# A change to a kernel

A Trainium2 kernel in raw Bass. Each change is traced through the code before it is run; then its result is given, and at the end why.

## The inputs

From the reference program:

~~~python
kernel_name = 'mk_recurrent_d2_jaxref_r8_2f9d27'
~~~

The reference program's inputs, by name, type and shape:

~~~text
L0_attn_x: float32 [2, 1024, 128]
L0_attn_W_dq: float32 [64, 128]
L0_attn_W_uq: float32 [128, 64]
L0_attn_W_dkv: float32 [64, 128]
L0_attn_W_uk: float32 [128, 64]
L0_attn_W_uv: float32 [128, 64]
L0_attn_W_o: float32 [128, 128]
L0_ffn_w_gate: float32 [352, 128]
L0_ffn_w_up: float32 [352, 128]
L0_ffn_w_down: float32 [128, 352]
L1_attn_Wq: float32 [6, 128, 128]
L1_attn_bq: float32 [6, 128]
L1_attn_Wk: float32 [6, 128, 128]
L1_attn_bk: float32 [6, 128]
L1_attn_Wv: float32 [6, 128, 128]
L1_attn_bv: float32 [6, 128]
L1_attn_Wo: float32 [6, 128, 128]
L1_attn_bo: float32 [6, 128]
L1_attn_g1: float32 [6, 128]
L1_attn_be1: float32 [6, 128]
L1_attn_W1: float32 [6, 128, 512]
L1_attn_b1: float32 [6, 512]
L1_attn_W2: float32 [6, 512, 128]
L1_attn_b2: float32 [6, 128]
L1_attn_g2: float32 [6, 128]
L1_attn_be2: float32 [6, 128]
L1_attn_gf: float32 [128]
L1_attn_bf: float32 [128]
L1_ffn_gate_w: float32 [128, 32]
L1_ffn_shared_gate_w: float32 [128, 256]
L1_ffn_shared_up_w: float32 [128, 256]
L1_ffn_shared_down_w: float32 [256, 128]
L1_ffn_routed_gate_w: float32 [32, 128, 256]
L1_ffn_routed_up_w: float32 [32, 128, 256]
L1_ffn_routed_down_w: float32 [32, 256, 128]
~~~

## The kernel

This version passes the check below. Parts that the changes do not touch are left out, as marked.

~~~python
from contextlib import ExitStack
import concourse.bass as bass
from concourse import mybir
F32 = mybir.dt.float32
BF16 = mybir.dt.bfloat16
U32 = mybir.dt.uint32
I32 = mybir.dt.int32
ALU = mybir.AluOpType
ACT = mybir.ActivationFunctionType
X = mybir.AxisListType.X
P = 128
B, T, C = 2, 1024, 128
# ... lines 13 to 36 left out
def pool_constants(pool, g):
    zeroed = 0
    for t, value in ((g.ident, 0.0), (g.minus_half, -0.5), (g.ones16, 1.0), (g.mask_tok, 0.0), (g.mask_key, 0.0), (g.zeros, 0.0),
# ... lines 40 to 43 left out
    pool.affine_select(out=g.ident, in_=g.ident, compare_op=ALU.not_equal, fill=1.0, base=0,
# ... lines 45 to 63 left out
def dve_masks(dve, g):
    dve.wait_ge(g.s_const, 8)
    dve.tensor_copy(g.ident16, g.ident).then_inc(g.s_mask, 1)
# ... lines 67 to 100 left out
def attention_and_ffn(nc, g, new_sem, x, a, f):
# ... lines 102 to 112 left out
    PIECES = sorted([(at, "w", n) for n, at in enumerate(W_AT)] + [(at, "x", n) for n, at in enumerate(X_AT)])
# ... lines 114 to 165 left out
    out_normed = new_sem("out_normed")
# ... lines 167 to 219 left out
    with ExitStack() as ctx:
# ... lines 221 to 234 left out
        p2 = [ps(f"p2_{i}", [P, 512]) for i in range(2)]
        po = ps("po", [P, 512])
        ptr = ps("ptr", [P, 4, 4, 32])
# ... lines 238 to 258 left out
        pw = [p1[0][:, 0, :], p1[0][:, 1, :], ptr[:, :, :, :].rearrange("p a b c -> p (a b c)")]
        pp = [p1[1][:, 0, :], p1[1][:, 1, :], p1[0][:, 0, :], p1[0][:, 1, :]]
        pt = [p2[0], p2[1]]
        pv = [po[:, :].rearrange("p (n c) -> p n c", c=C), ptr[:, :, :, :].rearrange("p a b c -> p a (b c)")]
# ... lines 263 to 274 left out
        def pe_weights(pe):
            pe.wait_ge(g.s_const, 1)
            pe.wait_ge(w_loaded, 16 * 6)
            for s, (out, lhs, rhs) in enumerate(steps):
# ... lines 279 to 283 left out
                if rhs is None:
                    pe.transpose(o, lhs[:, :], g.ident).then_inc(w_pe, 1)
                else:
                    pe.matmul(o, lhs[:, :], rhs[:, :], start=True, stop=True).then_inc(w_pe, 1)
        def pe_turn_x(pe, b):
# ... lines 289 to 291 left out
            for k in range(4):
                last = pe.transpose(pt[b % 2][:, P * k:P * k + P], g.xn[:, 4 * b + k, :], g.ident)
# ... lines 294 to 406 left out
        def score_bank(i, n):
            if last(i) and n % 4 >= 2:
                return p1[1][:, n % 4 - 2, :]
            return p2[n % 2]
        def pe_turn_xq(pe, n):
            buf = bank_free(pe, ("xt", 0, n))
            pe.wait_ge(q_done, 1 + PIECES.index((X_AT[n], "x", n)))
            for k in range(2):
                last = pe.transpose(buf[:, 0, P * k:P * k + P], g.xn[:, 2 * n + k, :], g.ident)
            last.then_inc(xt_turned, 1)
        def pe_turn_w(pe, n):
            buf = bank_free(pe, ("wt", 0, n))
            pe.wait_ge(q_done, 1 + PIECES.index((W_AT[(2, 3, 5)[n]], "w", (2, 3, 5)[n])))
            if n < 2:
                for k in range(5 * n, (5, 8)[n]):
                    at = WROWS * (k - 5 * n)
                    last = pe.transpose(buf[:, 0, at:at + WROWS], w_gu[:, C * k:C * k + C], g.ident[0:WROWS, 0:WROWS])
            else:
                for c, (lo, w) in enumerate(CHUNKS):
                    last = pe.transpose(buf[0:w, 0, P * c:P * c + P], w_dn[:, lo:lo + w], g.ident)
# ... lines 427 to 434 left out
        def pe_turn_h(pe, t):
            buf = bank_free(pe, ("turn", 0, t))
            pe.wait_ge(h_quant, t + 1)
            for c, (lo, w) in enumerate(CHUNKS):
                last = pe.transpose(buf[0:w, 0, P * c:P * c + P], hid_q[:, t % 2, lo:lo + w], g.ident)
# ... lines 440 to 447 left out
        def pe_params(pe):
            buf = bank_free(pe, ("params", 0, 0))
            pe.wait_ge(g.params_cols_in, 16 * 7)
            pe.transpose(buf[:, 0, 0:10 * LAYERS], g.by_row, g.ident[0:10 * LAYERS, 0:10 * LAYERS]).then_inc(params_turned, 1)
        def pe_units(pe, G, sub):
            for kind, i, n in units_at(G, sub):
                if kind == "max":
                    pe_unit(pe, i, n)
                if kind == "top0":
                    pe_max_half(pe, n)
                if kind == "top":
                    pe_max(pe, i)
                if kind == "wt":
                    pe_turn_w(pe, n)
                if kind == "xt":
                    pe_turn_xq(pe, n)
                if kind == "up":
                    pe_up(pe, n)
                if kind == "turn":
                    pe_turn_h(pe, n)
                if kind == "down":
                    pe_down(pe, n)
                if kind == "params":
                    pe_params(pe)
        def pe_unread(pe, bank, n):
            for _ in range(n):
                pe.matmul(bank, g.ident16, g.ident16.unsqueeze(1).to_broadcast([P, 4, P]), start=True, stop=True)
        def pe_unit(pe, i, u):
            qt, heads = UNITS[u]
            pe_unread(pe, ptr[:, :, :, :].rearrange("p k r m -> p k (r m)"), UNREAD.get((i, u), 0))
            buf = bank_free(pe, ("max", i, u))
            if u == 0:
                after(pe, packed, i, PACKED, 0)
            keys = (qt + 1) * P
            for n, h in enumerate(heads):
                for lo in range(0, keys, 512):
                    w = min(512, keys - lo)
                    bank = n + lo // 512
                    diag = lo + w == keys
                    last = pe.matmul(buf[:, bank, 0:w], q_at(i, h, qt * P, P, KROWS), k_at(i, h, lo, w, KROWS),
                                     start=True, stop=not diag)
                    if diag:
                        last = pe.matmul(buf[:, bank, w - P:w], g.ident16, g.mask_tok16, start=False, stop=True)
            last.then_inc(sc1_ready, 1)
        def pe_max_half(pe, f):
            pe_unread(pe, ptr[:, :, :, :].rearrange("p k r m -> p k (r m)"), 5)
            buf = bank_free(pe, ("top0", 0, f))
            pe.wait_ge(sc1_reduced, (LOW, NU)[f])
            pe.transpose(buf[0:16, 0, 0:P], rowmax[:, f, :, :].rearrange("p r t -> p (r t)"), g.ident).then_inc(max0_turned, 1)
        def pe_max(pe, i):
            buf = bank_free(pe, ("top", i, 0))
            after(pe, sc1_reduced, i, NU, NU)
            pe.transpose(buf[0:32, 0, 0:P], rowmax[:, :, :, :].rearrange("p f r t -> p (f r t)"), g.ident).then_inc(max_turned, 1)
        def pe_scores(pe, i, s, r):
            q, kt = STEPS[s]
            j = max(0, kt - 4 * q)
            n = 4 * s + r
            if not last(i) or n < 2:
                after(pe, exp_done, i, 4 * NS, n - 1)
            elif n < 4:
                released(pe, LAST_USER[1])
            else:
                after(pe, exp_done, i, 4 * NS, n - 3)
            bank = score_bank(i, n)
            done = pe.matmul(bank[:, P * j:512], k_at(i, r, kt * P, P), q_at(i, r, 512 * q + P * j, 512 - P * j),
                             start=True, stop=kt < 4 * q)
            if kt >= 4 * q:
                done = pe.matmul(bank[:, P * j:P * j + P], g.ident16, g.mask_key16, start=False, stop=True)
            done.then_inc(sc2_ready, 1)
        def pe_values(pe, i, s):
            q, kt = STEPS[s]
            j = max(0, kt - 4 * q)
            if s == 0:
                after(pe, v_staged, i, 1, 5)
            if kt == 0:
                after(pe, out_kept, i, 2, q)
            for r in range(4):
                after(pe, exp_done, i, 4 * NS, 4 * s + r + 1)
                last = pe.matmul(po[32 * r:32 * r + 32, P * j:512], v_now[i % 2][:, r, kt, :], probs[:, 4 * (s % 2) + r, P * j:512],
                                 start=kt == 0, stop=kt == 4 * q + 3)
            last.then_inc(pv_done, 1)
        def pe_turn(pe, i, q):
            after(pe, out_kept, i, 2, q + 1)
            after(pe, out_normed, i, 2, q)
            for k in range(4):
# ... lines 533 to 538 stand in the diff
                pe_units(pe, NS * i + s, -1)
                if first(i) and s in (0, 4):
                    pe.wait_ge(max0_row, (16, 32)[s // 4])
                pe_scores(pe, i, s, 0)
                pe_scores(pe, i, s, 1)
                pe_units(pe, NS * i + s, 0)
                if s > 0:
                    pe_values(pe, i, s - 1)
                if s == 4 and not first(i):
                    pe_turn(pe, i - 1, 1)
                if s == 8:
                    pe_turn(pe, i, 0)
                pe_scores(pe, i, s, 2)
                pe_units(pe, NS * i + s, 1)
                pe_scores(pe, i, s, 3)
                pe_units(pe, NS * i + s, 2)
            pe_values(pe, i, NS - 1)
        def act_units(act, G):
            for kind, _, n in units_at(G, 0):
                if kind == "xt":
                    act.wait_ge(xt_turned, n + 1)
                    act.activation(x_qt[:, XQ * n:XQ * n + XQ], bank_of(("xt", 0, n))[:, 0, 0:XQ], ACT.Copy).then_inc(x_staged, 1)
                if kind == "wt":
                    buf = bank_of(("wt", 0, n))
                    act.wait_ge(wt_turned, n + 1)
                    if n < 2:
                        lo, hi = (0, 5 * WROWS, 8 * WROWS)[n:n + 2]
                        act.activation(wt_gu[:, lo:hi], buf[:, 0, 0:hi - lo], ACT.Copy).then_inc(wt_kept, 1)
                    else:
                        act.activation(wt_dn[:, 0:2, :].rearrange("p c n -> p (c n)"), buf[:, 0, 0:2 * P], ACT.Copy)
                        act.activation(wt_dn[0:96, 2, :], buf[0:96, 0, 2 * P:3 * P], ACT.Copy).then_inc(wt_kept, 1)
                if kind == "up":
                    act.wait_ge(gu_ready, n + 1)
                    if n >= 2:
                        act.wait_ge(h_made, n - 1)
                    act.activation(silu[:, n % 2, :], bank_of(("up", 0, n))[:, 0, 0:FF], ACT.Silu).then_inc(silu_done, 1)
                if kind == "turn":
                    buf = bank_of(("turn", 0, n))
                    act.wait_ge(h_turned, n + 1)
                    if n >= 2:
                        act.wait_ge(y_ready, n - 1)
                    act.activation(hid_t[:, n % 2, 0:2, :].rearrange("p c n -> p (c n)"), buf[:, 0, 0:2 * P], ACT.Copy).then_inc(h_kept, 1)
                    act.activation(hid_t[0:96, n % 2, 2, :], buf[0:96, 0, 2 * P:3 * P], ACT.Copy).then_inc(h_kept, 1)
                if kind == "down":
                    act.wait_ge(y_ready, n + 1)
                    act.activation(g.gate[:, C * n:C * n + C], bank_of(("down", 0, n))[:, 0, 0:C], ACT.Copy).then_inc(y_kept, 1)
                if kind == "params":
                    pt_cols = bank_of(("params", 0, 0))[:, 0, 0:10 * LAYERS]
                    act.wait_ge(params_turned, 1)
                    act.activation(g.cols, pt_cols, ACT.Copy)
                    act.activation(g.cols_neg, pt_cols[:, 0:2 * LAYERS], ACT.Copy, scale=-1.0)
                    act.activation(g.cols_up, pt_cols[:, 0:2 * LAYERS], ACT.Identity, bias=g.ones[:, 0:1]).then_inc(params_kept, 1)
            if G in UP_AT[1:]:
                act_silu(act, UP_AT.index(G) - 1)
        def act_silu(act, b):
            here = g.gate[:, 4 * C * b:4 * C * b + 4 * C]
            act.wait_ge(y_kept, 4 * b + 4)
            act.activation(here, here, ACT.Silu).then_inc(y_silu, 1)
        def act_item(act, i):
            for s, (q, kt) in enumerate(STEPS):
                j = max(0, kt - 4 * q)
                for r in range(4):
                    n = 4 * s + r
                    after(act, sc2_ready, i, 4 * NS, n + 1)
                    if r == 0:
                        after(act, pv_done, i, NS, s - 1)
                    act.activation(probs[:, 4 * (s % 2) + r, P * j:512], score_bank(i, n)[:, P * j:512], ACT.Exp).then_inc(exp_done, 1)
                    if r == 1:
                        act_units(act, NS * i + s)
                if s == 0 and not first(i):
                    act_keep(act, i - 1, 1)
                if s == 4:
                    act_keep(act, i, 0)
        def act_keep(act, i, q):
            after(act, pv_done, i, NS, 4 if q == 0 else NS)
            after(act, out_turned, i, 2, q)
            act.activation(out_t[:, :], po[:, :], ACT.Copy).then_inc(out_kept, 1)
        def dve_unit(dve, i, u):
            qt, heads = UNITS[u]
            h, n, keys = heads[0], len(heads), (qt + 1) * P
# ... lines 619 to 659 left out
        def dve_norm(dve, i, q):
            after(dve, out_turned, i, 2, q + 1)
            if q == 1:
                after(dve, out_normed, i, 2, 1)
            else:
                after(dve, out_normed, i, 2, 0)
            dve.reciprocal(rden[:, :, :], ptr[:, :, :, D]).then_inc(out_link, 1)
            after(dve, out_link, i, 2, q + 1)
            for k in range(4):
                last = dve.tensor_tensor(g.attn[:, (i * TB + 4 * q + k) * 32:(i * TB + 4 * q + k + 1) * 32].rearrange("p (r m) -> p r m", m=D),
                                         ptr[:, k, :, 0:D], rden[:, k, :].unsqueeze(2).to_broadcast([P, 4, D]), ALU.mult)
            last.then_inc(out_normed, 1)
# ... lines 672 to 685 left out
        def dve_piece_scale(dve, p):
            _, kind, n = PIECES[p]
# ... lines 688 to 698 left out
        def pool_piece_norm(pool, p):
            _, kind, n = PIECES[p]
# ... lines 701 to 705 left out
        def dve_piece_round(dve, p):
            _, kind, n = PIECES[p]
# ... lines 708 to 715 left out
        def pool_piece_dequant(pool, p):
            _, kind, n = PIECES[p]
# ... lines 718 to 755 left out
        def dve_sum(dve, b):
# ... lines 757 to 761 left out
            after(dve, out_normed, 4 * seq + 3, 2, half + 1)
# ... lines 763 to 777 left out
        def dve_quantise(dve, G, half):
            for p, (at, _, _) in enumerate(PIECES):
# ... lines 780 to 811 left out
        def pool_item(pool, i):
            for s in range(NS):
# ... lines 814 to 816 left out
                for p, (at, _, _) in enumerate(PIECES):
# ... lines 818 to 826 left out
                if G - 1 in SUM_AT:
                    pool_rstd1(pool, SUM_AT.index(G - 1))
        def max_to_pack(sp, i, f, done):
            dst = g.qpack[KROWS:SROWS, i % PACK_RING * 4 * T:(i % PACK_RING + 1) * 4 * T]
            sp.dma_start(dst.rearrange("p (r f n) -> p r f n", r=4, f=2)[:, :, f, :],
                         g.max_dram[2 * i + f].rearrange("p (r t) q -> p r (t q)", r=4)).then_inc(done, 16)
        def sp_max_half(sp, f):
            sp.wait_ge(max0_split, f + 1)
            sp.dma_start(g.max_dram[f].rearrange("p n q -> n p q"), max_part[0:16, :, :]).then_inc(max0_stored, 16)
            sp.wait_ge(max0_stored, 16 * f + 16)
            max_to_pack(sp, 0, f, max0_row)
        def sp_max(sp, i):
            after(sp, max_split, i - 1, 1, 1)
            for f in range(2):
                sp.dma_start(g.max_dram[2 * i + f].rearrange("p n q -> n p q"), max_part[16 * f:16 * f + 16, :, :]).then_inc(max_stored, 16)
            after(sp, max_stored, i - 1, 32, 32)
            for f in range(2):
                max_to_pack(sp, i, f, max_row)
        def pool_stage(pool, i):
            after(pool, pv_done, i, NS, -NS)
            pool.tensor_copy(v_now[i % 2][:, :, :, 0:D].rearrange("p r t m -> p (r t) m"),
                             g.v_aug[:, i * 4 * TB * D:(i + 1) * 4 * TB * D].rearrange("p (a m) -> p a m", m=D)).then_inc(v_staged, 1)
        with nc.Block() as block:
            @block.sync
            def _(sp):
                for b in range(4):
                    sp.dma_start(g.x[:, 4 * b:4 * b + 4, :], x[:, 4 * b:4 * b + 4, :]).then_inc(x_in[b], 16)
                sp.dma_start(w_gu[:, 0:4 * C].rearrange("p (g k) -> p g k", k=C), f.w_gate.rearrange("(g p) k -> p g k", p=WROWS)).then_inc(fw_in, 16)
                sp.dma_start(w_gu[:, 4 * C:8 * C].rearrange("p (g k) -> p g k", k=C), f.w_up.rearrange("(g p) k -> p g k", p=WROWS)).then_inc(fw_in, 16)
                sp.dma_start(w_dn[:, :], f.w_down).then_inc(fw_in, 16)
                sp.wait_ge(g.s_zero, 3)
                sp.dma_start(g.kpack[KROWS:SROWS, :].rearrange("p (r n) -> p r n", n=512),
                             g.ones16.unsqueeze(1).to_broadcast([3, PACK_RING * 4 * T // 512, 512])).then_inc(ones_in, 16)
                sp_stores(sp, 0)
                sp.wait_ge(stored[0], 16 * 6)
                pack(sp, g, 0, packed_first, range(0, 6))
                sp_stores(sp, 1)
                pack(sp, g, 1, packed, range(0, 3))
                sp_max_half(sp, 0)
                pack(sp, g, 1, packed, range(3, 9))
                sp_max_half(sp, 1)
                for i in range(ITEMS):
                    if not first(i):
                        sp_max(sp, i)
                    if i + 2 < ITEMS:
                        if i + 2 == 4:
                            sp.wait_ge(stored[1], 16 * 6)
                        sp.wait_ge(packed, PACKED * (i + 1))
                        after(sp, sc2_ready, i, 4 * NS, (3 - PACK_RING) * 4 * NS)
                        pack(sp, g, i + 2, packed)
                    if i == 2:
                        load_transformer_params(sp, g, f.next)
                    if i == 3:
                        clear_slots(sp, g)
                sp.wait_ge(max0_row, 32)
                sp.wait_ge(max_row, 32 * (ITEMS - 1))
            @block.tensor
            def _(pe):
                pe_weights(pe)
                pe.wait_ge(w_kept, len(steps))
                pe_turn_x(pe, 0)
                pe_turn_x(pe, 1)
                pe_project(pe, 0)
                pe_project(pe, 1)
                pe_turn_x(pe, 2)
                pe_turn_x(pe, 3)
                pe_project(pe, 2)
                pe_project(pe, 3)
                pe.wait_ge(g.s_mask, 3)
                pe_unread(pe, p2[0][:, :].rearrange("p (k n) -> p k n", n=P), 18)
                pe.wait_ge(rest1, 8)
                pe.wait_ge(vkept, NQ)
                pe.wait_ge(packed_first, PACKED - 16 * 6)
                pe.wait_ge(packed_pool, 16 * 6)
                for u in range(LOW):
                    pe_unit(pe, 0, u)
                pe_max_half(pe, 0)
                for u in range(LOW, REST[0][0]):
                    pe_unit(pe, 0, u)
                pe.wait_ge(ones_in, 16)
# ... lines 907 to 912 stand in the diff
                    act.dma_start(t[:, :], src).then_inc(w_loaded, 16)
                act_weights(act)
                act_turned_x(act, 0)
                act_turned_x(act, 1)
                act_parts(act, 0)
                act_values(act, 0)
                act_values(act, 1)
                act_turned_x(act, 2)
                act_turned_x(act, 3)
                act_parts(act, 1)
                act.wait_ge(stored[0], 16 * 6)
                act_values(act, 2)
                act_values(act, 3)
                act.wait_ge(stored[1], 16 * 6)
                for i in range(ITEMS):
                    act_item(act, i)
                act_keep(act, ITEMS - 1, 1)
                act_silu(act, 3)
            @block.vector
            def _(dve):
                dve_stats(dve, 0)
                dve_stats(dve, 1)
                dve_normed(dve, 0)
                dve_normed(dve, 1)
                dve_stats(dve, 2)
                dve_stats(dve, 3)
                dve_parts(dve, 0)
                dve_normed(dve, 2)
                dve_normed(dve, 3)
                dve_parts(dve, 1)
                dve_masks(dve, g)
                for u in range(LOW):
                    dve_unit(dve, 0, u)
                dve_max_half(dve, 0)
                for u in range(LOW, REST[0][0]):
                    dve_unit(dve, 0, u)
                for i in range(ITEMS):
                    dve_item(dve, i)
                dve_norm(dve, ITEMS - 1, 1)
                dve_sum(dve, 3)
                dve_sum_normed(dve, 3)
            @block.gpsimd
            def _(pool):
                pool_constants(pool, g)
                for b in range(4):
                    pool_rstd0(pool, b)
                pool_masks(pool, g)
                for v in v_now:
                    pool.memset(v[:, :, :, D:D + 1], 1.0).then_inc(v_staged, 1)
                    pool.memset(v[:, :, :, D + 1:], 0.0).then_inc(v_staged, 1)
                pool.wait_ge(ones_in, 16)
                pool.wait_ge(stored[0], 16 * 6)
                pack(pool, g, 0, packed_pool, range(6, 9))
                pool.wait_ge(vkept, NQ)
                pool_stage(pool, 0)
                for i in range(ITEMS):
                    pool_item(pool, i)
                pool.memset(g.eps, ATT_EPS)
                pool.wait_ge(g.params_rows_in, 16 * 9)
                pool.tensor_tensor(g.rows[:, 3, :], g.rows[:, 3, :], g.b2_rows, ALU.add)
                pool_rstd1(pool, 3)
LAYERS = 6
DFF = 512
CH = 64
NCH = 512 // CH
ATT_EPS = 1e-6
VAR = 4
DVE_VARS, ACT_VARS, POOL_VARS = [0, 1], [2], [3]
G1, BE1, G2, BE2 = (LAYERS * n for n in range(2, 6))
B1 = LAYERS * 6
def transformer_and_mixture(nc, g, new_sem, a):
    s = Shared()
    s.flip_ready = new_sem("lt_flip_ready")
    s.flip_kept = new_sem("lt_flip_kept")
    s.flip_turned = new_sem("lt_flip_turned")
    s.x_ready = new_sem("lt_x_ready")
    s.xt_ready = new_sem("lt_xt_ready")
    s.wa_in = new_sem("lt_wa_in")
    s.wb1_in = new_sem("lt_wb1_in")
    s.wb2_in = new_sem("lt_wb2_in")
# ... lines 993 to 1016 left out
    s.ln_done = new_sem("lt_ln_done")
    s.rden_done = new_sem("lt_rden_done")
    s.y_done = new_sem("lt_y_done")
# ... lines 1020 to 1092 left out
    with ExitStack() as ctx:
# ... lines 1094 to 1125 left out
        earlier = sb("earlier", [P, P])
# ... lines 1127 to 1147 left out
        pj = [ps("pj0"), ps("pj1")]
        pa = ps("pa", (P, 2, 512))
        pn, pst = ps("pn"), ps("pst")
        pb = [ps("pb0"), ps("pb1")]
        p_gu, p_x, p_d = pj, [pa[:, 0, :], pa[:, 1, :]], [pn, pst]
        def pe_project_q(pe, l, k):
# ... lines 1154 to 1158 left out
            pe.matmul(pj[0][:, :], wq[:, :], x_t[:, k, :], start=True, stop=True).then_inc(s.proj_q, 1)
        def pe_project_k(pe, l, k):
            t = l * 4 + k
            after(pe, s.ln_done, t, 1, 0)
            pe.matmul(pj[1][:, :], wk[:, :], x_t[:, k, :], start=True, stop=True).then_inc(s.proj_k, 1)
        def pe_values(pe, l, k):
            t = l * 4 + k
            after(pe, s.q_done, t, 1, 1)
            for ch in range(NCH):
                for par in range(2):
                    last = pe.matmul(pj[0][64 * par:64 * par + 64, CH * ch:CH * ch + CH], x_t[:, k, CH * ch:CH * ch + CH],
                                     wv[:, :].rearrange("c (q a m) -> c q a m", a=2, m=D)[:, :, par, :], start=True, stop=True)
            last.then_inc(s.v_proj, 1)
        def pe_keys(pe, l, k):
# ... lines 1173 to 1176 left out
            for half in range(2):
                for c in range(4):
                    ch = 4 * half + c
                    last = pe.transpose(pj[half][0:64, P * c:P * c + P], k_t[k % 2][:, CH * ch:CH * ch + CH], g.ident)
                last.then_inc(s.kd_turned, 1)
        def pe_den(pe, l, k):
# ... lines 1183 to 1185 left out
            pe.matmul(pj[1][:, :], g.block_mask, qk_c[:, :], start=True, stop=True).then_inc(s.den_ready, 1)
# ... lines 1187 to 1222 left out
        def pe_update(pe, l, k, ch):
            t = l * 4 + k
            if ch == 0:
                after(pe, s.kd_kept, t, 2, 2)
                after(pe, s.st_kept, t, NCH, 0)
                if HALF(k) == 1:
                    for r in range(4):
                        rows_ = slice(32 * r, 32 * r + 32)
                        pe.matmul(pst[rows_, 0:32], g.ident[rows_, rows_], carry[rows_, SEQ(k), :], start=True, stop=False, skip_group_check=True)
            else:
                after(pe, s.st_kept, t, NCH, ch)
            for r in range(4):
                v = v_st[k % 2][:, ch, r, :, :]
                v = bass.AP(v.tensor, v.offset, [v.ap[0], [32 + 2 * D, 2], [1, 2 * D]])
                last = pe.matmul(pst[32 * r:32 * r + 32, 0:32].rearrange("p (w m) -> p w m", w=2), k_d[k % 2][:, ch, 32 * r:32 * r + 32], v,
                                 start=ch == 0 and HALF(k) == 0, stop=True, skip_group_check=True)
            last.then_inc(s.st_ready, 1)
        def pe_out(pe, l, k):
            t = l * 4 + k
            if k == 0:
                after(pe, s.wb1_in, l, 32, 32)
            after(pe, s.y_done, t, 1, 1)
            after(pe, s.r2_done, t, 1, 0)
            for j in range(4):
                last = pe.matmul(pb[0][:, P * j:P * j + P], y_t[:, P * j:P * j + P], wo[:, :], start=True, stop=True)
            last.then_inc(s.o_ready, 1)
        def pe_turn(pe, l, k, xh_done, bank_free, per, c, done):
            t = l * 4 + k
            after(pe, xh_done, t, 4, 4)
            if bank_free is s.xt_ready:
                pe.wait_ge(s.xt_ready, min(t + 4, 4 * LAYERS))
            else:
                after(pe, bank_free, t, per, c)
            for j in range(4):
                last = pe.transpose(pb[1][:, P * j:P * j + P], xh[:, j, :], g.ident)
            last.then_inc(done, 1)
        def pe_up(pe, l, k, c):
            t = l * 4 + k
            if c == 0:
                after(pe, s.y1t_done, t, 1, 1)
                after(pe, s.r1_done, t, 1, 1)
            if c >= 2:
                after(pe, s.gelu_done, t, 4, c - 1)
            pe.matmul(pb[c % 2][:, :], w1[:, P * c:P * c + P], y1_t[:, :], start=True, stop=True).then_inc(s.h_ready, 1)
        def pe_down(pe, l, k, j):
            t = l * 4 + k
            if j == 0:
                if k == 0:
                    after(pe, s.wb2_in, l, 16, 16)
                after(pe, s.gelu_done, t, 4, 4)
            for c in range(4):
                last = pe.matmul(pb[0][:, P * j:P * j + P], h_t[:, c, P * j:P * j + P], w2[:, c, :], start=c == 0, stop=c == 3)
            if j == 3:
                last.then_inc(s.f_ready, 1)
        flips = [pj[0], pj[1], pn, pst]
        xn_banks = [pa[:, 0, :], pa[:, 1, :], pn, pst]
        def pe_first_flip(pe, k):
            for j in range(4):
                n = TB * SEQ(k) + TB - 1 - (4 * HALF(k) + j)
                last = pe.matmul(flips[k][:, P * j:P * j + P], g.rev, g.xn[:, n, :], start=True, stop=True)
            last.then_inc(s.flip_ready, 1)
        def pe_first_turn(pe, k):
            pe.wait_ge(s.flip_kept, k + 1)
            if k >= 2:
                pe.wait_ge(s.xt_ready, k - 1)
            for j in range(4):
                last = pe.transpose(pb[k % 2][:, P * j:P * j + P], x_tok[:, k, j, :], g.ident)
            last.then_inc(s.flip_turned, 1)
        def pe_route_turn(pe, b):
            if b >= 2:
                pe.wait_ge(s.flip_kept, b + 1)
            for j in range(4):
                last = pe.transpose(xn_banks[b][:, P * j:P * j + P], g.xn[:, 4 * b + j, :], g.ident)
            last.then_inc(r.xn_turned, 1)
        def pe_route_gate(pe, ch):
            if ch == 0:
                pe.wait_ge(r.xn_kept, 4)
                pe.wait_ge(r.small_in, 64)
                pe.wait_ge(s.xt_ready, 3)
            for n in range(4 * ch, 4 * ch + 4):
                last = pe.matmul(pb[0][:, E * n:E * n + E], xn_t[:, P * n:P * n + P], gate_w[:, :], start=True, stop=True)
            if ch == 3:
                last.then_inc(r.logits_ready, 1)
        def pe_route_counts(pe):
            pe.wait_ge(r.one_hot_done, 1)
            pe.wait_ge(r.iota_done, 4)
            one = one_hot[:, :, :].rearrange("p a b -> p (a b)")
            pe.matmul(pb[0][:, :], earlier[:, :], one, start=True, stop=True)
            pe.matmul(pb[1][:, :], g.ones, one, start=True, stop=True).then_inc(r.counts_ready, 1)
        def pe_slot(pe, i1, i2, i3, i4):
# ... lines 1313 to 1318 stand in the diff
                    pe_attend(pe, *i2, ch - 1)
                if i2 and ch < NCH:
                    pe_scores(pe, *i2, ch, 1)
                if i2 and ch > 0:
                    pe_update(pe, *i2, ch - 1)
                if i2 == (0, 0) and ch < 4:
                    pe_route_gate(pe, ch)
                if ch == 0:
                    if i2:
                        pe_den(pe, *i2)
                    if i4:
                        for j in range(4):
                            pe_down(pe, *i4, j)
                    if i1:
                        pe_project_q(pe, *i1)
                if ch == 1 and i3:
                    pe_out(pe, *i3)
                if ch == 2 and i1:
                    pe_project_k(pe, *i1)
                if ch == 3 and i4 and i4[0] < LAYERS - 1:
                    pe_turn(pe, *i4, s.xh2_done, s.gelu_done, 4, 4, s.t2_done)
                if ch == 4 and i1:
                    pe_values(pe, *i1)
                if ch == 5 and i3:
                    pe_turn(pe, *i3, s.xh1_done, s.xt_ready, 1, 4, s.t1_done)
                if ch == 6:
                    if i1:
                        pe_keys(pe, *i1)
                    if i3:
                        pe_up(pe, *i3, 0)
                if ch == 7 and i3:
                    pe_up(pe, *i3, 1)
                if ch == 8 and i2 == (0, 0):
                    pe_route_counts(pe)
                if ch == 8 and i3:
                    pe_up(pe, *i3, 2)
                    pe_up(pe, *i3, 3)
        def act_feature(act, l, k, n):
            t = l * 4 + k
            ready, done = ((s.proj_q, s.q_done), (s.proj_k, s.k_done))[n]
            after(act, ready, t, 1, 1)
            after(act, done, t, 1, 0)
            at = LAYERS * n + l
            act.activation(expo[:, n, :], pj[n][:, :], ACT.Relu, bias=g.cols_neg[:, at:at + 1], scale=-1.0).then_inc(s.relu_done, 1)
            after(act, s.relu_done, t, 2, n + 1)
            act.activation(expo[:, n, :], expo[:, n, :], ACT.Exp, scale=-1.0).then_inc(s.qk_exp, 1)
        def mask_q(eng, op, l, k, v, done):
            after(eng, s.q_done, l * 4 + k, 1, 1)
            after(eng, s.a_ready, l * 4 + k, NCH, -NCH)
            if v in POOL_VARS:
                carry_waits(eng, g.carried)
            last = op(qz[k % 2][:, v, :], q_t[k % 2][:, :], g.var_mask[:, v:v + 1])
            if v in (POOL_VARS[-1], ACT_VARS[-1], DVE_VARS[-1]):
                last.then_inc(done, 1)
        def act_keys(act, l, k):
            t = l * 4 + k
            for half in range(2):
                after(act, s.kd_turned, t, 2, half + 1)
                after(act, s.st_ready, t, NCH, -NCH)
                for par in range(2):
                    last = act.activation(k_d[k % 2][64 * par:64 * par + 64, 4 * half:4 * half + 4, :].rearrange("p c f -> p (c f)"),
                                          pj[half][0:64, :], ACT.Copy)
                last.then_inc(s.kd_kept, 1)
        def act_den(act, l, k):
            t = l * 4 + k
            after(act, s.den_ready, t, 1, 1)
            after(act, s.y_done, t, 1, 0)
            act.activation(r_den[:, :], pj[1][:, :], ACT.Ln, bias=g.eps[:, 0:1]).then_inc(s.ln_done, 1)
            after(act, s.ln_done, t, 1, 1)
            act.activation(r_den[:, :], r_den[:, :], ACT.Exp, scale=-1.0).then_inc(s.rden_done, 1)
        def act_turned(act, l, k, ready, out, gain, shift, done):
            t = l * 4 + k
            after(act, ready, t, 1, 1)
            act.activation(out, pb[1][:, :], ACT.Identity, bias=g.cols[:, shift + l:shift + l + 1], scale=g.cols[:, gain + l:gain + l + 1]).then_inc(done, 1)
        def act_gelu(act, l, k, c):
            t = l * 4 + k
            after(act, s.h_ready, t, 4, c + 1)
            after(act, s.f_ready, t, 1, 0)
            act.activation(h_t[:, c, :], pb[c % 2][:, :], ACT.Gelu, bias=g.cols[:, B1 + 4 * l + c:B1 + 4 * l + c + 1]).then_inc(s.gelu_done, 1)
        def act_first_flip(act, k):
            act.wait_ge(s.flip_ready, k + 1)
            act.activation(x_tok[:, k, :, :].rearrange("p n c -> p (n c)"), flips[k][:, :], ACT.Copy).then_inc(s.flip_kept, 1)
        def act_first_turned(act, k):
            act.wait_ge(s.flip_turned, k + 1)
            act.activation(x_t[:, k, :], pb[k % 2][:, :], ACT.Copy).then_inc(s.xt_ready, 1)
# ... lines 1404 to 1406 left out
        def act_route(act, t):
            if t == 0:
                act.wait_ge(r.counts_ready, 1)
                act.activation(n_earlier[:, :, :].rearrange("p a b -> p (a b)"), pb[0][:, :], ACT.Copy).then_inc(r.counts_kept, 1)
                act.activation(n_tile[:, :, :].rearrange("p a b -> p (a b)"), pb[1][:, :], ACT.Copy).then_inc(r.counts_kept, 1)
# ... lines 1412 to 1418 left out
        def act_slot(act, i1, i2, i3, i4):
            mask = lambda o, i, m: act.activation(o, i, ACT.Copy, scale=m)
            if i2:
                act_den(act, *i2)
# ... lines 1423 to 1425 left out
            if i4 and i4[0] < LAYERS - 1:
# ... lines 1427 to 1436 left out
            if i2:
                act_route(act, 4 * i2[0] + i2[1])
# ... lines 1439 to 1442 left out
        def dve_feature(dve, l, k, n):
# ... lines 1444 to 1447 left out
            at = LAYERS * n + l
            dve.scalar_tensor_tensor(out[k % 2][:, :], pj[n][:, :], g.cols_up[:, at:at + 1], expo[:, n, :], ALU.add, ALU.max).then_inc(done, 1)
        def dve_values(dve, l, k):
# ... lines 1451 to 1458 left out
            for par in range(2):
# ... lines 1460 to 1463 left out
                dve.tensor_tensor(out, four(pj[0]), four(bv_now), ALU.add).then_inc(s.v_kept, 1)
# ... lines 1465 to 1493 left out
        def dve_residual(dve, l, k, ready, residual_ready, residual, r_done, used, c):
# ... lines 1495 to 1498 left out
            dve.tensor_tensor(res[:, :, :].rearrange("p n c -> p (n c)"), pb[0][:, :], residual, ALU.add).then_inc(r_done, 1)
# ... lines 1500 to 1519 left out
        def dve_out_norm(dve, l, k):
            turned = 0 if l * 4 + k <= 4 * LAYERS - 4 else 4 * LAYERS - 4 - (l * 4 + k)
# ... lines 1522 to 1534 left out
        def dve_route_top(dve, ch):
            wide = [P, NT, E]
            logit = pb[0][:, :].rearrange("p (n e) -> p n e", e=E)
# ... lines 1538 to 1588 left out
        def dve_slot(dve, i1, i2, i3, i4):
            mask = lambda o, i, m: dve.tensor_scalar(o, i, m, None, ALU.mult)
            for ch in range(NCH + 1):
                if i2 and ch < NCH:
                    dve_chunk(dve, *i2, ch)
                if i2 and ch > 0:
                    dve_state(dve, *i2, ch - 1)
                if i2:
                    dve_route(dve, 4 * i2[0] + i2[1], ch)
# ... lines 1598 to 1632 left out
            if i2:
                dve_attended(dve, *i2)
# ... lines 1635 to 1671 left out
        def pool_slot(pool, i1, i2, i3, i4):
# ... lines 1673 to 1685 left out
            if i2:
                pool_bo(pool, *i2)
                pool_route(pool, 4 * i2[0] + i2[1])
# ... lines 1689 to 1712 left out
        def slots(slot, eng):
            def item(l, k, ahead):
                n = k + ahead
                at = (l + n // 4, n % 4)
                if isinstance(l, int) and not 0 <= 4 * at[0] + at[1] < 4 * LAYERS:
# ... lines 1718 to 1722 left out
            for l in range(LAYERS):
                layer(l)
        LAST = 4 * LAYERS
        LAST2, LAST3 = (LAYERS - 1, 2), (LAYERS - 1, 3)
# ... lines 1727 to 1762 left out
        def pe_turn_x(pe, k):
# ... lines 1764 to 1766 left out
            pe.transpose(p_x[k % 2][:, 0:P], xs_buf[:, k % 8, :], g.ident).then_inc(m.x_turned, 1)
# ... lines 1768 to 1794 left out
        def pe_flip(pe, k):
# ... lines 1796 to 1798 left out
            for j in range(4):
                last = pe.matmul(pb[k % 2][:, P * (3 - j):P * (3 - j) + P], g.rev, x_b[:, k, j, :], start=True, stop=True)
# ... lines 1801 to 1817 left out
        def pe_shared(pe):
            for k in range(2 * NQ):
# ... lines 1820 to 1822 left out
                pe.matmul(pj[k % 2][:, :], sg_w[:, P * c:P * c + P], xn_t[:, 512 * b:512 * b + 512], start=True, stop=True)
# ... lines 1824 to 1828 left out
        def pe_shared_down(pe, b):
# ... lines 1830 to 1834 left out
            for n in range(4 * b, 4 * b + 4):
                for c in range(2):
                    last = pe.matmul([pn, pst, pb[0], pb[1]][b][:, C * (n % 4):C * (n % 4) + C],
# ... lines 1838 to 1857 left out
        def act_between(act, k):
# ... lines 1859 to 1863 left out
            for tile in FLIP_AT.get(k, ()):
                act.wait_ge(f.flipped, tile + 1)
                n = TB * SEQ(tile) + TB - 4 * HALF(tile) - 4
                act.activation(g.s1[:, n:n + 4, :].rearrange("p n c -> p (n c)"), pb[tile % 2][:, :], ACT.Copy).then_inc(f.kept, 1)
# ... lines 1868 to 1948 left out
        with nc.Block() as block:
            @block.sync
            def _(sp):
# ... lines 1952 to 1955 left out
                for l in range(1, LAYERS):
# ... lines 1957 to 1964 left out
            def _(pe):
# ... lines 1966 to 1989 left out
            def _(act):
# ... lines 1991 to 2012 left out
                for k in range(2 * NQ):
                    b, c = k // 2, k % 2
                    act.wait_ge(f.s_up, k + 1)
                    act.activation(hs_t[:, c, 512 * b:512 * b + 512], pj[k % 2][:, :], ACT.Silu).then_inc(f.s_silu, 1)
# ... lines 2017 to 2021 left out
            def _(dve):
# ... lines 2023 to 2042 left out
                for b in range(5):
                    if b < 4:
# ... lines 2045 to 2047 left out
                        dve.tensor_tensor(four, four, [pn, pst, pb[0], pb[1]][b][:, :], ALU.add).then_inc(f.summed, 1)
# ... lines 2049 to 2057 left out
            def _(pool):
# ... lines 2059 to 2093 left out
def load_transformer_params(sp, g, a):
    for n, src in enumerate((a.bq, a.bk, a.g1, a.be1, a.g2, a.be2)):
        sp.dma_start(g.by_row[n * LAYERS:(n + 1) * LAYERS, :], src).then_inc(g.params_cols_in, 16)
    sp.dma_start(g.by_row[6 * LAYERS:10 * LAYERS, :], a.b1.rearrange("l (c p) -> (l c) p", p=P)).then_inc(g.params_cols_in, 16)
    for n, src in enumerate((a.bv, a.bo, a.g1, a.be1, a.g2, a.be2, a.b2)):
        row = g.rows[:, n, :] if n < len(ROWS) else g.b2_rows
        sp.dma_start(row, bass.AP(src.tensor, src.offset, [[0, P], [1, LAYERS * C]])).then_inc(g.params_rows_in, 16)
# ... lines 2101 to 2112 left out
def recurrent_two_layer_kernel(nc, x, W_dq, W_uq, W_dkv, W_uk, W_uv, W_o, ffn_w_gate, ffn_w_up, ffn_w_down,
# ... lines 2114 to 2116 left out
    with ExitStack() as ctx:
# ... lines 2118 to 2122 left out
        g.ident = sb(ctx, "ident", [P, P])[:, :]
# ... lines 2124 to 2139 left out
        g.rows = sb(ctx, "rows", [P, len(ROWS), LAYERS * C])[:, :, :]
        g.rows_f = sb(ctx, "rows_f", [P, 2, C])[:, :, :]
        g.cols = sb(ctx, "cols", [C, 10 * LAYERS])[:, :]
        g.cols_neg, g.cols_up = sb(ctx, "cols_neg", [C, 2 * LAYERS])[:, :], sb(ctx, "cols_up", [C, 2 * LAYERS])[:, :]
# ... lines 2144 to 2148 left out
        with ExitStack() as inner:
            g.gate = sb(inner, "gate", [P, NT * C])[:, :]
            g.by_row = sb(inner, "params_by_row", [10 * LAYERS, C])[:, :]
            g.b2_rows = sb(inner, "b2_rows", [P, LAYERS * C])[:, :]
# ... lines 2153 to 2202 left out
~~~

## The check

Each version is built for the chip and then run in the instruction-level simulator with its race detector on. The run must end, and the outputs must be finite and agree with the reference within bounds. A version can fail by a data race, a semaphore race, a deadlock, NaN or inf, wrong values, a read of memory that it has not written, or a refusal by the build. The simulator fills memory that was never written with NaN and refuses most reads of bytes that still belong to an earlier tile.

## Change 1, to the kernel above

~~~diff
--- before.py
+++ after.py
@@ -533,6 +533,9 @@
                 last = pe.transpose(ptr[:, k, :, :].rearrange("p r m -> p (r m)"), out_t[:, P * k:P * k + P], g.ident)
             last.then_inc(out_turned, 1)
         def pe_item(pe, i):
+            if i == 1:
+                pe.wait_ge(out_normed, 1)
+                pe_unread(pe, ptr[:, :, :, :].rearrange("p k r m -> p k (r m)"), 4)
             if not first(i):
                 after(pe, max_row, i - 1, 32, 32)
             for s in range(NS):
@@ -907,6 +910,7 @@
                 for i in range(ITEMS):
                     pe_item(pe, i)
                 pe_turn(pe, ITEMS - 1, 1)
+                pe_unread(pe, p2[0][:, :].rearrange("p (k n) -> p k n", n=P), 28)
             @block.scalar
             def _(act):
                 for t, src in ((w_uq, a.W_uq), (w_o, a.W_o), (w_dq, a.W_dq), (w_dkv, a.W_dkv), (w_uv, a.W_uv), (w_uk, a.W_uk)):
@@ -1313,6 +1317,9 @@
             if i3 == (0, 0):
                 pe.wait_ge(r.counts_kept, 2)
             for ch in range(NCH + 1):
+                if i2 == (LAYERS - 1, 3) and ch in (3, 4, 5):
+                    for _ in range((6, 2, 2)[ch - 3]):
+                        pe.matmul(pj[1][:, 0:P], g.ident, g.ident, start=True, stop=True)
                 if i2 and ch < NCH:
                     pe_scores(pe, *i2, ch, 0)
                 if i2 and ch > 0:
~~~

### Trace

1. The diff by hunk.
 - `pe_item`: for `i == 1`, wait `out_normed >= 1`, then 4 unread matmuls over the `ptr` bank.
 - Tensor block: after `pe_turn(pe, ITEMS - 1, 1)`, 28 unread matmuls over `p2[0]`, with no increment.
 - `pe_slot`: for `i2 == (5, 3)`, 6, 2 and 2 matmuls into `pj[1][:, 0:P]` at `ch` 3, 4 and 5, from `g.ident`, with no wait or increment.

2. Hunk 1, data. Does anyone still read `ptr`? `pe_turn(pe, i, 0)` runs in item 0 at `s == 8`; `pe_turn(pe, i - 1, 1)` runs in item 1 at `s == 4`. At the start of item 1 the bank holds turn (0,0). Its readers are `dve.reciprocal(rden..., ptr[:, :, :, D])` and four `tensor_tensor`; the last carries `out_normed`. The reciprocal is covered by `out_link`, awaited before the multiplies. Value 1 means that (0,0) has been consumed. Norm (0,1) needs `out_turned` 2, raised later by PE, so no other increment can meet the wait. The later transposes into `ptr` are on PE, whose matmuls complete in program order.

3. Hunk 1, progress. Could the wait come too early? `pe_turn(0,1)` already needs one norm by `s == 4` of item 1. The new wait asks for it before item 1's first scores. Its producer needs `out_turned` 1, given in item 0. The exact place of `dve_norm` in `dve_item` is left out, so no cycle can be shown from the printed lines.

4. Hunk 1, operands. The call has the form already used in `pe_unit`: `g.ident16` stationary, a 4 by 128 broadcast moving, 512 fp32 outputs in one bank. `ident16` was written in `dve_masks` before `s_mask`, awaited by PE through `s_mask >= 3`. Closed.

5. Hunk 2. Is `p2[0]` still being read? For the last item, `n % 4 >= 2` goes to `p1[1]`, and `n % 4` of 0 and 1 go to `p2`. The last use of `p2[0]` is n = 44. `pe_values(pe, i, NS - 1)` with `NS` 12 waits for `4 * 11 + r + 1`, up to 48 for this item. Exp 44 has ended before the new writes. In the next phase the printed uses of the flip banks begin with PE writes, and readers wait on semaphores of those later PE matmuls. This hunk shows no fault.

6. Hunk 3, operands. `g.ident` is 128 by 128, the output is 128 columns in one bank, and `start=True, stop=True` leaves no accumulation. Values matter only if a needed result in `pj[1]` is hit.

7. Hunk 3, who uses `pj[1]` in that slot? Slot `i2 = (5, 3)` has t = 23, and the item one ahead has index 24 = 4 * LAYERS, outside `item`'s range test, so `i1` is empty. Thus `pe_project_k`, `pe_values` and `pe_keys` are absent. At `ch == 0`, `pe_den` writes `pj[1]` and raises `den_ready` to 24. ScalarE then runs `act.activation(r_den[:, :], pj[1][:, :], ACT.Ln, ...).then_inc(s.ln_done, 1)`, to 24.

8. What makes PE wait for that read? In ordinary slots `pe_project_k` at `ch == 2` has `after(pe, s.ln_done, t, 1, 0)`: for an item one ahead this is exactly the current slot's Ln. Here that call is skipped together with its wait. The new matmuls at `ch == 3` have none.

9. Could another wait cover it? At `ch` 0, `pe_down` for t = 21 takes `gelu_done`. At `ch` 1, `pe_out` for t = 22 takes `y_done >= 23`, which is what the Ln itself needs before starting; it does not follow the Ln. `pe_update` waits on `st_kept` and `kd_kept`; the latter comes from the prior key stage. At `ch` 3 the second turn is off, since `i4[0]` is 5. `pe_turn` for `i3` at `ch` 5 comes after the new writes of `ch` 3. Its xt_ready bound is `min(26, 24)` and names no Ln. The waits inside `pe_scores` and `pe_attend` are left out; the printed `dve_slot` drives chunks without needing `rden` until `dve_attended` after the loop.

10. Consequence. PE writes columns 0:128 of `pj[1]` while ScalarE may still read the full bank. The Trainium skill's PSUM page says engines do not arbitrate, and a TensorE write beside a ScalarE read of one bank and quadrant is a collision. Time normally separates them, but no printed semaphore does.

11. Ranking: the unordered `pj[1]` write against the Ln read is the chief fault. Hunk 1's possible early wait is weaker, and hunk 2 is covered by `exp_done`. The forecast is a data race in the last attention slot, with doubt left by the unprinted waits of `pe_scores` and `pe_attend`.

Verdict before the run: it fails with a data race (chance of passing: 30 in 100).

### Result

The version failed with a data race.

~~~text
PsumBankConflict: PSUM bank conflict (core 0): PE WRITE(lt_pj1) and the earlier Activation READ(lt_pj1) both use PSUM bank 1, partitions 0-31, and nothing orders them: the earlier instruction is Activation instruction #946 and engine PE is only synchronized with Activation instructions through #945.
Prior Instruction I-16719 : ACT Activation wait:S[lt_y_done]>=23 out=[dt.float32@lt_r_den_set:[[512, 128], [1, 512]]] in=[dt.float32@lt_pj1_set:[[512, 128], [1, 512]], dt.float32@g_eps_set:[[1, 128], [1, 1]], 1, 0] func=ActivationFunctionType.Ln  update:S[lt_ln_done]++1
Current Instruction I-14722 :  PE Matmult out=[dt.float32@lt_pj1_set:[[512, 128], [1, 128]]] in=[dt.float32@g_ident_set:[[128, 128], [1, 128]], dt.float32@g_ident_set:[[128, 128], [1, 128]]] start_tensor_calc=True stop_tensor_calc=True tile_size=(128, 128) tile_position=(0, 0) 
~~~

## Trying a fix

Steps 7 to 10 found it: Activation instruction #946 is the Ln of item 23, awaiting `lt_y_done` 23 and raising `lt_ln_done`. PE, synchronized only through #945, writes `lt_pj1`. PE must await `ln_done` 24 before its first added matmul; later ones inherit that order.

~~~diff
--- before.py
+++ after.py
@@ -1319,4 +1319,5 @@
             for ch in range(NCH + 1):
                 if i2 == (LAYERS - 1, 3) and ch in (3, 4, 5):
+                    after(pe, s.ln_done, 4 * i2[0] + i2[1], 1, 1)
                     for _ in range((6, 2, 2)[ch - 3]):
                         pe.matmul(pj[1][:, 0:P], g.ident, g.ident, start=True, stop=True)
~~~

The wait asks for 24 on `ln_done`, raised by the reading Ln itself, so all ten matmuls follow the read. The Ln needs `den_ready` from `ch` 0 and `y_done` 23, which `pe_out` already awaits at `ch` 1, so no cycle appears. The waits at `ch` 4 and 5 are already met. The remaining risk is an unprinted use of this bank or a later hidden fault. Chance of passing: 90 in 100.

The patched version passed the check.

The pass confirms that awaiting `ln_done` 24 orders the added matmuls after the Ln, with no cycle in the simulator; the patched version was not run on a chip. It cures the fault with the order that the shared bank requires. All three hunks stay. Given up is overlap: PE's `ch` 3 filler, and the scores queued behind it, cannot start before the Ln ends. Hunks 1 and 2 were not tested alone.

## Why change 1 failed

The rule comes from the message and the Trainium skill's PSUM page: a TensorE write and a ScalarE read of one bank and quadrant must be ordered. The chip does not arbitrate; an overlap raises `PSUM_COLLISION` and can corrupt the read, and a write landing before the read would destroy the denominators in columns 0:128. Overlap on a chip: not run.

Before the change, the printed lines show no PE write to `pj[1]` in this slot after `pe_den`, so the wait that vanished with `pe_project_k` was not missed.

The trace in hindsight. The forecast was right. Step 8 decided it, with steps 7 and 9. Step 10's "Time normally separates them" is a guess. Steps 3 and 9 rested on left-out lines: the place of `dve_norm`, and the waits in `pe_scores` and `pe_attend`. The message settles the latter: no wait ahead of the reported matmul orders PE after the Ln. The doubt about progress in step 3 is settled for the simulator by the patched version, which keeps that wait and both other hunks.

To carry over. When matmuls are added to a pipeline, list the earlier accesses by other engines to the same bank and quadrant, and find the wait that orders PE after each. Check that this wait is not inside a call that the slot skips, as an emptied stage does in a last slot.
